# A change to a kernel

A Trainium2 kernel in raw Bass. Each change is traced through the code before it is run; then its result is given, and at the end why.

## The inputs

From the reference program:

~~~python
kernel_name = 'mk_cond_resid_d2_seqx_r2_08221c'
_drawn_inputs = setup_inputs
def setup_inputs(seed: int=0):
    np.random.seed(seed)
    _w = jnp.asarray
    def _rec_inputs():
        import jax
        import jax.numpy as jnp
        _rk = jax.random.key(seed)
        x = -0.0003929 + 0.9999 * jax.random.normal(jax.random.fold_in(_rk, 1), (4, 1024, 1024), jnp.float32)
        _lenS = 1024 - jax.random.randint(jax.random.fold_in(_rk, 7), (4,), 0, max(1, 1024 // 4) + 1, jnp.int32)
        _lenS2 = 1024 - jax.random.randint(jax.random.fold_in(_rk, 8), (4,), 0, max(1, 1024 // 4) + 1, jnp.int32)
        cond_2048 = 0.00782532 + 1.00527 * jax.random.normal(jax.random.fold_in(_rk, 11), (4, 1024), jnp.float32)
        return (x, cond_2048)
    x, cond_2048 = _rec_inputs()
    def _L0_cond_setup():
        import jax, jax.numpy as jnp
        import numpy as np
        HEADS = 16
        EPS = 1e-06
        def _rms_norm(x, g):
            xf = x.astype(jnp.float32)
            y = xf * jax.lax.rsqrt(jnp.mean(xf * xf, axis=-1, keepdims=True) + EPS)
            return y.astype(x.dtype) * g
        key = jax.random.key(seed)
        ks = jax.random.split(key, 6)
        b, n, dim, emb_dim = (4, 1024, 1024, 1024)
        d_head = dim // HEADS
        return {'x': jax.random.normal(ks[0], (b, n, dim), jnp.float32), 'emb': jax.random.normal(ks[1], (b, 1, emb_dim), jnp.float32), 'W_emb': jax.random.normal(ks[2], (emb_dim, 2 * dim), jnp.float32) * emb_dim ** (-0.5), 'b_emb': jnp.zeros((2 * dim,), jnp.float32), 'g_norm': jnp.ones((dim,), jnp.float32), 'W_qkv': jax.random.normal(ks[3], (dim, 3 * dim), jnp.float32) * dim ** (-0.5), 'g_q': jnp.ones((d_head,), jnp.float32), 'g_k': jnp.ones((d_head,), jnp.float32), 'W_out': jax.random.normal(ks[4], (dim, dim), jnp.float32) * dim ** (-0.5)}
    _L0_cond_all = _L0_cond_setup()
    _L0_cond_in = {k: v for k, v in _L0_cond_all.items() if k in ('W_emb', 'b_emb', 'g_norm', 'W_qkv', 'g_q', 'g_k', 'W_out')}
    del _L0_cond_all
    def _L1_cond_setup():
        import jax, jax.numpy as jnp
        import numpy as np
        key = jax.random.key(seed)
        k1, k2, k3 = jax.random.split(key, 3)
        B, L, D, K = (4, 2048, 1024, 4)
        x = jax.random.normal(k1, (B, L, D), dtype=jnp.float32)
        w = jax.random.normal(k2, (K, 1, D), dtype=jnp.float32) * 0.1
        b = jax.random.normal(k3, (D,), dtype=jnp.float32) * 0.1
        return {'x': x, 'w': w, 'b': b}
    _L1_cond_all = _L1_cond_setup()
    _L1_cond_in = {k: v for k, v in _L1_cond_all.items() if k in ('b',)}
    del _L1_cond_all
    return {'x': x, 'cond_2048': cond_2048, 'L0_cond_W_emb': _L0_cond_in['W_emb'], 'L0_cond_b_emb': _L0_cond_in['b_emb'], 'L0_cond_g_norm': _L0_cond_in['g_norm'], 'L0_cond_W_qkv': _L0_cond_in['W_qkv'], 'L0_cond_g_q': _L0_cond_in['g_q'], 'L0_cond_g_k': _L0_cond_in['g_k'], 'L0_cond_W_out': _L0_cond_in['W_out'], 'L1_cond_b': _L1_cond_in['b']}
def setup_inputs(seed=0):
    import zlib
    import numpy as np
    out = dict(_drawn_inputs(seed))
    spreads = {'L0_cond_b_emb': (0.0, 0.1),
     'L0_cond_g_norm': (1.0, 0.578),
     'L0_cond_g_q': (1.0, 0.6),
     'L0_cond_g_k': (1.0, 0.6)}
    factors = {}
    for name, (base, spread) in spreads.items():
        noise = np.random.default_rng([zlib.crc32(name.encode()), seed]).standard_normal(out[name].shape)
        drawn = base * np.exp(spread * noise) if base else spread * noise
        out[name] = jnp.asarray(drawn.astype(out[name].dtype))
    for name, factor in factors.items():
        out[name] = (out[name] * factor).astype(out[name].dtype)
    return out
~~~

## The kernel

This version passes the check below. Parts that the changes do not touch are left out, as marked.

~~~python
from contextlib import ExitStack
import numpy as np
import concourse.bass as bass
from concourse import mybir
P = 128
F32 = mybir.dt.float32
F16 = mybir.dt.float16
U32 = mybir.dt.uint32
I32 = mybir.dt.int32
ALU = mybir.AluOpType
ACT = mybir.ActivationFunctionType
AX = mybir.AxisListType
RMAX = bass.bass_isa.ReduceOp.max
EPS = 1e-6
DH = 64
# ... lines 16 to 18 left out
QKV_DOWN = 2.0 ** -16
# ... lines 20 to 23 left out
def need(eng, sem, count):
    if isinstance(count, int) and count <= 0:
        return
    eng.wait_ge(sem, count)
def dims(x, W_qkv):
    B, N, D = x.shape
    K = D // P
    assert N == D and K == 8 and B >= 3 and W_qkv.shape == (D, 3 * D)
    return B, N, D, K
def bass_cond_attention_conv(nc, x, cond, W_emb, b_emb, g_norm, W_qkv, g_q, g_k, W_out, b_conv, out):
    B, N, D, K = dims(x, W_qkv)
    U = B * K
    with ExitStack() as ctx:
        def sb(name, shape, dt):
            return ctx.enter_context(nc.sbuf_tensor(name, shape, dt))
        const = dict(
            eye32=sb("eye32", [P, P], F32), eye16=sb("eye16", [P, P], F16),
# ... lines 41 to 45 left out
            carry=sb("carry", [P, U], F32),
            g_qk=sb("g_qk", [P, DH], F32),
            l_scale=sb("l_scale", [P, 1], F32),
            taps=sb("taps", [P, B, K], F32), conv_b=sb("conv_b", [P, K], F32),
# ... lines 50 to 53 left out
        o_dram = nc.dram_tensor("o_dram", [B * (K // 2) * K, P, 4 * P], F16, kind="Internal").ap()
# ... lines 55 to 57 left out
def prepare(nc, const, w_dram, mod_dram, x, cond, W_emb, b_emb, g_norm, W_qkv, g_q, g_k, W_out, b_conv):
    B, N, D, K = dims(x, W_qkv)
    NE = 2 * D // 512
    rows = B * K + 4 * K
    row_embb, row_g, row_cb = B * K, B * K + 2 * K, B * K + 3 * K
    with ExitStack() as ctx:
# ... lines 64 to 67 left out
        def sem(name):
            return ctx.enter_context(nc.semaphore(name))
# ... lines 70 to 169 left out
            nc.gpsimd.tensor_copy(const["eye16"][:], const["eye32"][:]).then_inc(eyed, 1)
# ... lines 171 to 175 left out
        def _(act):
            act.wait_ge(wo_scaled, 1)
            for c in range(K):
                nc.scalar.activation(const["wo"][:, c, 0, :], wo_raw[:, c, :], ACT.Copy,
                                     scale=wo_top[:, 3:4]).then_inc(wo_hi, 1)
            for c in range(K):
# ... lines 182 to 184 left out
                for j in range(3):
                    nc.scalar.activation(by_head(c, 0, j), raw_by_head(c, j), ACT.Copy,
                                         scale=wq_inv[:, c:c + 1]).then_inc(wq_hi, 1)
# ... lines 188 to 193 left out
            nc.tensor.transpose(ps_s[:, 0:rows], small[:], const["eye32"][0:rows, 0:rows]).then_inc(small_t, 1)
# ... lines 195 to 308 left out
            step(nc.vector.tensor_copy(const["taps"][:], smallT[:, 0:B * K].rearrange("p (b c) -> p b c", c=K)))
            step(nc.vector.tensor_scalar(const["taps"][:, B - 1, :], const["taps"][:, B - 1, :], 1.0, None, ALU.add))
            step(nc.vector.tensor_copy(const["conv_b"][:], smallT[:, row_cb:rows]))
def main(nc, const, w_dram, mod_dram, xn_dram, o_dram, x, W_qkv, out):
    B, N, D, K = dims(x, W_qkv)
    U = B * K
    NS = 2 * K
    HN = N // 2
    KH = K // 2
    NG = K // 2
    QG = 2 * P
    TAPS = B
    H = TAPS - 1
    INV_UP = 2.0 ** 22
    x_t = x.rearrange("b n d -> (b n) d")
    out_t = out.rearrange("b n d -> (b n) d")
    with ExitStack() as ctx:
# ... lines 326 to 329 left out
        def sem(name):
            return ctx.enter_context(nc.semaphore(name))
        w_sb = sb("w_sb", [P, K, 2, 6 * DH], F16)
        xn_sb = sb("xn_sb", [P, K, 2 * K, P], F16)
        stage = sb("stage", [P, 2, 2 * KH, 3 * DH], F32)
        x_in = sb("x_in", [P, D], F32)
# ... lines 336 to 345 left out
        oT = sb("oT", [P, QG], F32)
        oT_pair = sb("oT_pair", [P, 2, QG], F16)
        oT_in = sb("oT_in", [P, K, 2, QG], F16)
        xr = sb("xr", [P, 2, HN], F32)
        eye_x = sb("eye_x", [P, P], F32)
        one = sb("one", [P, 1], F32)
        y_now = sb("y_now", [P, 2], F32)
        yT = sb("yT", [P, 4, H + QG], F32)
        ends = sb("ends", [P, K, H], F32)
        acc = sb("acc", [P, 4, QG], F32)
        pair = sb("pair", [P, 2, D], F16)
        pairT = sb("pairT", [P, 2 * K, P], F16)
        rows = sb("rows", [P, 2, D], F32)
# ... lines 359 to 364 left out
        scores = psum("scores", [P, 2, N], F32)
        values = psum("values", [P, 512], F32)
        proj = psum("proj", [P, 2, 512], F32)
        misc = psum("misc", [P, 512], F32)
        gate = sem("gate")
        w_in = [sem(f"w_in{i}") for i in range(4)]
        xn_in = [sem(f"xn_in{i}") for i in range(K)]
# ... lines 372 to 378 left out
        x_mod = sem("x_mod")
        x_hi = sem("x_hi")
        x_lo = sem("x_lo")
        xT_in = sem("xT_in")
        x_st = sem("x_st")
        qkv_mm = sem("qkv_mm")
        qkv_ev = sem("qkv_ev")
        h_sq = sem("h_sq")
        h_ss = sem("h_ss")
# ... lines 388 to 391 left out
        h_lo = sem("h_lo")
        v_hi = sem("v_hi")
        v_lo = sem("v_lo")
        h_tr = sem("h_tr")
        h_ev = sem("h_ev")
# ... lines 397 to 400 left out
        exp_done = sem("exp_done")
# ... lines 402 to 413 left out
        o_hi = sem("o_hi")
        o_low = sem("o_low")
        o_st = sem("o_st")
# ... lines 417 to 423 stand in the diff
        op_mm = sem("op_mm")
        y_ev = sem("y_ev")
        halo = sem("halo")
        cv = sem("cv")
        f_tr = sem("f_tr")
        f_ev = sem("f_ev")
        f_st = [sem(f"f_st{i}") for i in range(2)]
        block = ctx.enter_context(nc.Block())
        quarters = (
            ((0, 0, 4), (1, 0, 3)),
            ((1, 3, 4), (2, 0, 4), (3, 0, 1)),
            ((3, 1, 4), (4, 0, 4)),
            ((5, 0, 4), (6, 0, 2)),
# ... lines 437 to 439 left out
        def in_units(unit, eng, load_rows=None):
            for u in range(U):
                if load_rows and u % K == 0 and u // K + 1 < B:
                    load_rows(u // K + 1)
# ... lines 444 to 457 stand in the diff
            return isinstance(u, int)
        @block.sync
        def _(sp):
# ... lines 461 to 467 left out
            def load_x(v):
                need(sp, x_lo, v)
                passed()
                sp.wait_ge(h_ss, 2 * (v - K) + 2)
                passed()
                sp.dma_start(x_in[:], x_t[bass.ds(v * P, P), :]).then_inc(x_ld, 16)
            def transpose_x(v, pair_, xT_, done):
                sp.wait_ge(x_lo, v + 1)
                passed()
                sp.dma_start_transpose(xT_, pair_.rearrange("p a n -> p (a n)")).then_inc(done, 16)
            def store_xn(v):
# ... lines 479 to 482 left out
                sp.dma_start(xn_dram[bass.ds(v - K, 1)].rearrange("a p n -> (a p) n"),
                             pairT[:].rearrange("p c n -> p (c n)")).then_inc(x_st, 16)
            def keep_xn(v):
                sp.wait_ge(xn_in[K - 1], 16 * (v // K + 1))
                sp.wait_ge(xT_in, 16 * (v - K))
                sp.sem_inc(xT_in, 16)
                sp.wait_ge(x_st, 16 * (v - K))
                sp.sem_inc(x_st, 16)
# ... lines 491 to 497 left out
            def load_xn(b, t):
                sp.wait_ge(qkv_mm, K * (b * K - 1) + t + 1)
                sp.wait_ge(x_st, 16 * ((b - 1) * K + t + 1))
                sp.dma_start(xn_sb[:, t].rearrange("p c n -> p (c n)"), xn_dram[(b - 1) * K + t]
                             ).then_inc(xn_in[t], 16)
# ... lines 503 to 509 left out
            def store_o(u, g):
                sp.wait_ge(o_low, NG * u + g + 1)
                passed()
                sp.dma_start(o_dram[bass.ds((u // K) * (NG * K) + g * K + u % K, 1)].rearrange("a p n -> (a p) n"),
                             oT_pair[:].rearrange("p s n -> p (s n)")).then_inc(o_st, 16)
            def load_oT(T):
                need(sp, op_mm, 2 * T)
                passed()
                sp.wait_ge(o_st, 16 * (NG * (T + K - 1) + 2))
                passed()
                sp.dma_start(oT_in[:].rearrange("p c s n -> p c (s n)"),
                             o_dram[bass.ds(T * (K // 2), K)].rearrange("c p n -> p c n")).then_inc(oT_ld, 16)
            def x_block(T, par):
                return x_t[bass.ds((T - par) * P, QG), par * HN:(par + 1) * HN].rearrange("(a p) n -> p a n", p=P)
            def load_xr(T, par):
                need(sp, op_mm, 2 * T)
                passed()
                sp.dma_start(xr[:], x_block(T, par)).then_inc(xr_ld, 16)
            def store_out(T, par, hh):
                sp.wait_ge(f_ev, 2 * T + hh + 1)
# ... lines 530 to 548 stand in the diff
                batch_ends = static(u) and u // K + 1 < B
                direct = batch_ends and u % K == K - 1
# ... lines 551 to 565 stand in the diff
                    if p == 1:
                        if begun:
                            store_o(u - 1, 2)
                        if outs and not last:
                            load_xr(T, par)
                    if p == 2:
                        if xs and direct:
                            transpose_x(v, pair, xn_sb[:, K - 1], xn_in[K - 1])
                        elif xs:
                            if begun:
                                sp.wait_ge(x_st, 16 * u)
                                passed()
                            transpose_x(v, pair, pairT[:], xT_in)
                    if p == 3:
                        if fins:
                            store_out(T - 1, 1 - par, 0)
                        if begun:
                            store_o(u - 1, 3)
                        if xs and direct:
                            keep_xn(v)
                        elif xs:
# ... lines 587 to 598 stand in the diff
                    if p == 6:
                        if xs and not (static(u) and v + 1 >= U):
                            load_x(v + 1)
                        if more:
                            load_w(w + 1, 2)
# ... lines 604 to 610 stand in the diff
            for v in range(K):
                sp.dma_start(first_x[v], x_t[v * P:(v + 1) * P, :]).then_inc(first_x_ld[v], 16)
                if v == 0:
# ... lines 614 to 616 left out
            for v in range(K):
                transpose_x(v, first_pair[v % 4], xn_sb[:, v], xn_in[v])
            for i in range(4):
                load_w(1, i)
            load_x(K)
# ... lines 622 to 643 stand in the diff
        def _(pe):
            def score(u, p, par):
                need(pe, exp_done, slot(u, 2 * p))
                if p == 0:
                    pe.wait_ge(h_ev, 3 * u + 2)
                    pe.wait_ge(k_ev, u + 1)
                if p == KH:
                    pe.wait_ge(h_ev, 3 * u + 3)
# ... lines 652 to 661 left out
            def attend(u, g, par, part):
                n = NG * u + g
                if part == 0:
                    pe.wait_ge(inv_ev, n + 1)
                    if g == 0:
                        pe.wait_ge(v_lo, 2 * u + 2)
                    for i in range(4):
                        pe.wait_ge(pT_in[4 * (g % 2) + i], 16 * (2 * u + g // 2 + 1))
                for c in range(part * KH, (part + 1) * KH):
                    for i, j in ((0, 0), (1, 0), (0, 1)):
                        for h in range(2):
                            first = 4 * (g % 2) + h
# ... lines 674 to 690 left out
            def project(w, t, q0, q1, fins=None):
                if q0 == 0:
# ... lines 693 to 695 left out
                    if fins is not None and t < 2:
                        pe.wait_ge(y_ev, 2 * fins + t + 1)
                    if static(w) and w % K == 0:
                        pe.wait_ge(xn_in[t], 16 * (w // K + 1))
# ... lines 700 to 705 left out
                if q1 == 4:
                    last.then_inc(qkv_mm, 1)
            def stacks(w, hf, j, bank, free):
                pe.wait_ge(h_hi, 2 * w + hf + 1)
                pe.wait_ge(h_lo, 2 * w + hf + 1)
                need(pe, *free)
                f16_bank = bank.bitcast(F16).rearrange("p (a n) -> p a n", a=2)
                for a in range(2):
                    for t in range(KH):
# ... lines 715 to 749 stand in the diff
                last = u + 1 == U
                for p in range(K):
# ... lines 752 to 754 left out
                    elif p % 2 == 0 and begun:
# ... lines 756 to 766 left out
                    if outs and p >= 5 and not last:
                        free0 = ((oT_ld, 8 * (T - par) + 16), (xr_ld, 16 * (T + 1)), (eye_done, T - par + 2),
                                 (qkv_ev, K * w + 7) if qkv else (y_ev, 2 * T - 1))
                        free1 = ((h_ev, 3 * w + 2) if qkv else (y_ev, 2 * T),)
                        if p == 5:
                            out_product(T, par, 0, 0, oT_in, xr, free0)
# ... lines 773 to 788 stand in the diff
                    if fins and p == 1:
                        out_transposes(T - 1, 0, (k_ev, u + 1))
                    if fins and p == 4:
                        out_transposes(T - 1, 1, (f_ev, 2 * T - 1))
# ... lines 793 to 801 left out
            stacks(0, 0, 0, misc[:], (qkv_ev, 0))
            stacks(0, 0, 1, proj[:, 1, :], (qkv_ev, K))
            stacks(0, 1, 1, misc[:], (h_ev, 1))
# ... lines 805 to 825 stand in the diff
                s = 2 * p + h
                act.wait_ge(bias_done, slot(u, s) + 1)
                need(act, lo_done, slot(u, s) - 1)
                if s % 4 == 0:
                    need(act, inv_done, NG * u + s // 4 - 7)
                nc.scalar.activation(prob[:, h, :], scores[:, h, :], ACT.Exp, bias=bias[:, s:s + 1],
                                     scale=const["l_scale"][:, 0:1],
                                     accum_out=total[:, par * NS + s:par * NS + s + 1]).then_inc(exp_done, 1)
            def high(u, p, h):
                s = 2 * p + h
                act.wait_ge(exp_done, slot(u, s) + 1)
                need(act, pT_in[(s + 4) % 8], 16 * (2 * u + (s + 4) // 8))
                nc.scalar.activation(p_pair[:, s % 4, 0, :], prob[:, h, :], ACT.Copy).then_inc(hi_done, 1)
            def read_projection(w, t):
                hf = t // KH
                act.wait_ge(qkv_mm, K * w + t + 1)
# ... lines 842 to 844 left out
                nc.scalar.activation(stage[:, hf, 2 * (t % KH):2 * (t % KH) + 2, :],
                                     proj[:, t % 2, 0:6 * DH].rearrange("p (h n) -> p h n", h=2), ACT.Copy,
                                     scale=QKV_DOWN).then_inc(qkv_ev, 1)
            def squares(w, hf, free):
# ... lines 849 to 851 left out
                nc.scalar.activation(square[:].rearrange("p (t n) -> p t n", n=2 * DH),
                                     stage[:, hf, :, 0:2 * DH], ACT.Square).then_inc(h_sq, 1)
# ... lines 854 to 861 left out
            def high_values(w, par, hf):
                act.wait_ge(qkv_ev, K * w + (hf + 1) * KH)
                need(act, pv_done, NG * (w - 1))
                nc.scalar.activation(v_pair[:, par, 2 * KH * hf:2 * KH * (hf + 1), 0:DH],
                                     stage[:, hf, :, 2 * DH:3 * DH], ACT.Copy).then_inc(v_hi, 1)
            def read_stacks(w, par, hf, j, count, bank, done=h_ev):
                act.wait_ge(h_tr, 4 * w + count + 1)
                nc.scalar.activation(stack[:, par, 2 * j:2 * j + 2, hf * HN:(hf + 1) * HN],
                                     bank.bitcast(F16).rearrange("p (a n) -> p a n", a=2),
                                     ACT.Copy).then_inc(done, 1)
            def x_square(v, i, ring, buffer, loaded, dump, free):
                act.wait_ge(*loaded)
# ... lines 874 to 877 left out
            def x_high(v, buffer, pair_, free):
                act.wait_ge(x_mod, v + 1)
                need(act, *free)
                nc.scalar.activation(pair_[:, 0], buffer, ACT.Copy).then_inc(x_hi, 1)
            def inverse_rows(u, g):
                n = NG * u + g
                act.wait_ge(inv_tr, n + 1)
                need(act, all_mm, n)
                nc.scalar.activation(inv_row[:], inv_bank, ACT.Copy).then_inc(inv_ev, 1)
            def read_inverses(u, g):
                n = NG * u + g
                act.wait_ge(all_mm, n + 1)
                need(act, o_done, n)
                nc.scalar.activation(inv_all[:], values[:, QG:2 * QG], ACT.Copy,
                                     scale=1.0 / INV_UP).then_inc(all_ev, 1)
# ... lines 893 to 900 stand in the diff
                nc.scalar.activation(eye_x[:], const["eye32"][:], ACT.Copy,
                                     scale=y_now[:, 1:2]).then_inc(eye_done, 2)
# ... lines 903 to 915 stand in the diff
                last = u + 1 == U
                for p in range(K):
                    if last and p == 2:
# ... lines 919 to 927 stand in the diff
                        inverse_rows(u - 1, 3)
                    if p == 0:
                        if fins:
                            read_y(T - 1, T + par, 1)
# ... lines 932 to 1010 left out
            squares(0, 1, (h_ss, 1))
            read_stacks(0, 0, 0, 0, 0, misc[:])
            read_stacks(0, 0, 0, 1, 1, proj[:, 1, :])
            high_halves(0, 1)
            read_stacks(0, 0, 1, 1, 2, misc[:], k_ev)
# ... lines 1016 to 1037 stand in the diff
        def _(pool):
            def half_power(w, hf):
                pool.wait_ge(h_ms, 2 * w + hf + 1)
                need(pool, h_n, 2 * (2 * w + hf))
                nc.gpsimd.tensor_tensor(rs[:], ms[:], const["power"][:, 0:4 * KH], ALU.pow).then_inc(h_pw, 1)
            def half_low(w, hf):
# ... lines 1044 to 1049 left out
                last.then_inc(h_lo, 1)
            def low_values(w, par, hf):
                pool.wait_ge(v_hi, 2 * w + hf + 1)
                vp = v_pair[:, par, 2 * KH * hf:2 * KH * (hf + 1), :]
                nc.gpsimd.tensor_tensor(vp[:, :, DH:2 * DH], stage[:, hf, :, 2 * DH:3 * DH], vp[:, :, 0:DH],
                                        ALU.subtract).then_inc(v_lo, 1)
# ... lines 1056 to 1059 left out
                                        ALU.pow).then_inc(x_pw, 1)
            def x_low(v, buffer, pair_):
                pool.wait_ge(x_hi, v + 1)
# ... lines 1063 to 1069 stand in the diff
                for p in range(K):
                    if p == 0 and xs:
                        x_power(v, par, 2)
# ... lines 1073 to 1104 left out
        def _(dve):
# ... lines 1106 to 1114 left out
            def low(u, p, h):
                s = 2 * p + h
                dve.wait_ge(hi_done, slot(u, s) + 1)
                nc.vector.tensor_tensor(p_pair[:, s % 4, 1, :], prob[:, h, :], p_pair[:, s % 4, 0, :],
                                        ALU.subtract).then_inc(lo_done, 1)
            def read_keys(w, par):
                dve.wait_ge(h_tr, 4 * w + 3)
                nc.vector.tensor_copy(stack[:, par, 2:4, HN:2 * HN],
                                      misc[:].bitcast(F16).rearrange("p (a n) -> p a n", a=2)).then_inc(k_ev, 1)
            def sums(w, hf):
                n = 2 * w + hf
                dve.wait_ge(h_sq, n + 1)
                nc.vector.tensor_reduce(ms[:], square[:].rearrange("p (t d) -> p t d", d=DH), axis=AX.X,
                                        op=ALU.add).then_inc(h_ss, 1)
                dve.wait_ge(h_ss, n + 1)
# ... lines 1130 to 1151 left out
            def x_shift(v, buffer):
                dve.wait_ge(x_mul, v + 1)
                nc.vector.tensor_tensor(buffer, buffer, rows[:, 1], ALU.add).then_inc(x_mod, 1)
            def invert(u, g, par):
                n = NG * u + g
                dve.wait_ge(exp_done, slot(u, 4 * g) + 4)
# ... lines 1158 to 1164 left out
                nc.vector.scalar_tensor_tensor(out=inv_pair[:, g % 2, :, 2:4], in0=one_, scalar=INV_UP,
                                               in1=inv_pair[:, g % 2, :, 0:2], op0=ALU.mult,
                                               op1=ALU.subtract).then_inc(inv_done, 1)
            def scale_values(u, g):
# ... lines 1169 to 1172 left out
                nc.vector.tensor_tensor(oT[:], values[:, 0:QG], inv_all[:], ALU.mult).then_inc(o_done, 1)
            def set_scale(T):
                need(dve, y_ev, 2 * T)
                need(dve, eye_done, T)
                for i, name in enumerate(("y_scale", "back")):
                    nc.vector.tensor_scalar(y_now[:, i:i + 1], one[:], const[name][:, bass.ds(T, 1)], None,
                                            ALU.mult).then_inc(y_set, 1)
            def convolve(T, par, hh, i):
# ... lines 1181 to 1202 stand in the diff
                begun = not (static(u) and u == 0)
                last = u + 1 == U
                for p in range(K):
# ... lines 1206 to 1224 left out
                    if p == 3 and fins:
                        convolve(T - 1, 1 - par, 1, 1)
                    if p == 4 and qkv:
                        normalise(w, 0)
                    if p == 5 and qkv:
# ... lines 1230 to 1237 stand in the diff
                        convolve(T, par, 0, 0)
                    elif p == 7 and qkv:
                        read_keys(w, 1 - par)
# ... lines 1241 to 1260 left out
            for hf in range(2):
                sums(0, hf)
                normalise(0, hf)
# ... lines 1264 to 1274 stand in the diff
def kernel(**inputs):
    import numpy as _np
    import concourse.bacc as _bacc
# ... lines 1278 to 1289 left out
~~~

## The check

Each version is built for the chip and then run in the instruction-level simulator with its race detector on. The run must end, and the outputs must be finite and agree with the reference within bounds. A version can fail by a data race, a semaphore race, a deadlock, NaN or inf, wrong values, a read of memory that it has not written, or a refusal by the build. The simulator fills memory that was never written with NaN and refuses most reads of bytes that still belong to an earlier tile. The race detector takes semaphore waits and drains, with what follows from them, as order. Queue order serves between TensorE's matmuls and transposes, except in the row-tile case below; on another engine it does not order a compute instruction's write after an earlier compute instruction's read, whatever the distance. It also counts as data races, when nothing orders them, two engines on one PSUM bank and 32-partition quadrant, reads included; two matmuls from different row tiles of one tiling mode into one bank and quadrant; and two Pool instructions in which different Q7 cores both read or both write the same 16 partitions, the cores being counted from each operand's start partition. A wait on an engine's compute instruction covers its earlier compute instructions. Most reads of SBUF or PSUM bytes last written under another tensor's name are refused, padding included.

## Change 1, to the kernel above

~~~diff
--- before.py
+++ after.py
@@ -417,7 +417,9 @@
         oT_ld = sem("oT_ld")
         last_oT_ld = [sem(f"last_oT_ld{i}") for i in range(NG)]
         xr_ld = sem("xr_ld")
-        last_xr_ld = [sem(f"last_xr_ld{i}") for i in range(3)]
+        last_xr_ld = [sem(f"last_xr_ld{i}") for i in range(K + 1)]
+        op_first = sem("op_first")
+        y_first = sem("y_first")
         one_done = sem("one_done")
         y_set = sem("y_set")
         eye_done = sem("eye_done")
@@ -444,14 +446,29 @@
                 unit(u, u % 2, qkv=u + 1 < U, xs=u + K < U, outs=u >= K, fins=u > K)
         last_oT = [xn_sb[:, 2 * i:2 * i + 2].rearrange("p a c n -> p (a c n)").rearrange(
             "p (c s n) -> p c s n", c=K, s=2) for i in range(NG)]
-        last_xr = [w_sb[:].rearrange("p c s n -> p (c s n)").bitcast(F32)[:, i * D:(i + 1) * D].rearrange(
-            "p (a n) -> p a n", a=2) for i in range(3)]
+        w_f32 = w_sb[:].rearrange("p c s n -> p (c s n)").bitcast(F32)
+        last_xr = [x_.rearrange("p (a n) -> p a n", a=2) for x_ in (
+            pairT[:].rearrange("p c n -> p (c n)").bitcast(F32),
+            rows[:, 0], rows[:, 1], pair[:].rearrange("p a n -> p (a n)").bitcast(F32), x_in[:],
+            w_f32[:, 0:D], w_f32[:, D:2 * D], w_f32[:, 2 * D:3 * D],
+            xr[:].rearrange("p a n -> p (a n)"))]
+        stage_f32 = stage[:].rearrange("p a t n -> p (a t n)")
+        last_yT = stage_f32[:, 0:4 * (H + QG)].rearrange("p (m n) -> p m n", m=4)
+        last_acc = stage_f32[:, 4 * (H + QG):4 * (H + 2 * QG)].rearrange("p (m n) -> p m n", m=4)
         first_x = [pT[:, i].rearrange("p c n -> p (c n)").bitcast(F32) for i in range(K)]
         first_pair = [p_pair[:, i] for i in range(4)]
         square = x_in
         inv_bank = values[0:4, QG:QG + P].bitcast(F16)
-        def fin(hh):
-            return acc[:, 2 * hh:2 * hh + 2, :].rearrange("p m n -> p (m n)")
+        def odd_tail(T):
+            return static(T) and T >= U - K - 1 and T % 2 == 1
+        def yT_of(T):
+            return last_yT if odd_tail(T) else yT[:]
+        def acc_of(T):
+            return last_acc if odd_tail(T) else acc[:]
+        def fin(T, hh):
+            return acc_of(T)[:, 2 * hh:2 * hh + 2, :].rearrange("p m n -> p (m n)")
+        def o_half(u, g, i):
+            return last_oT[g][:, K - 1, i] if u == U - 1 else oT_pair[:, i]
         def slot(u, s):
             return NS * u + s
         def static(u):
@@ -530,19 +547,29 @@
                 passed()
                 cols = (4 * par + 2 * hh) * P
                 sp.dma_start(out_t[bass.ds((T - par) * P, QG), cols:cols + QG].rearrange("(a p) n -> p a n", p=P),
-                             fin(hh).rearrange("p (a n) -> p a n", a=2)).then_inc(f_st[hh], 16)
+                             fin(T, hh).rearrange("p (a n) -> p a n", a=2)).then_inc(f_st[hh], 16)
             def load_last_oT(g):
-                sp.wait_ge(o_st, 16 * (NG * (U - 1) + g + 1))
+                sp.wait_ge(o_st, 16 * (NG * (U - 2) + g + 1))
                 sp.wait_ge(qkv_mm, K * U)
-                sp.dma_start(last_oT[g].rearrange("p c s n -> p c (s n)"),
-                             o_dram[((B - 1) * NG + g) * K:((B - 1) * NG + g + 1) * K].rearrange("c p n -> p c n")
-                             ).then_inc(last_oT_ld[g], 16)
+                first = ((B - 1) * NG + g) * K
+                sp.dma_start(last_oT[g][:, 0:K - 1].rearrange("p c s n -> p c (s n)"),
+                             o_dram[first:first + K - 1].rearrange("c p n -> p c n")).then_inc(last_oT_ld[g], 16)
             def load_last_xr(i):
-                T = U - K + i
-                sp.wait_ge(qkv_mm, K * U)
-                if i >= 3:
-                    sp.wait_ge(op_mm, 2 * (T - 2))
-                sp.dma_start(last_xr[i % 3], x_block(T, i % 2)).then_inc(last_xr_ld[i % 3], 16)
+                T = U - K - 1 + i
+                if i == 0:
+                    sp.wait_ge(x_st, 16 * (U - K))
+                elif i < 3:
+                    sp.wait_ge(x_mod, U)
+                elif i == 3:
+                    sp.wait_ge(xn_in[K - 1], 16 * B)
+                elif i == 4:
+                    sp.wait_ge(h_ss, 2 * U)
+                    sp.wait_ge(x_lo, U)
+                elif i < 8:
+                    sp.wait_ge(qkv_mm, K * U)
+                else:
+                    sp.wait_ge(op_mm, 2 * (U - K - 1))
+                sp.dma_start(last_xr[i], x_block(T, T % 2)).then_inc(last_xr_ld[i], 16)
             def unit(u, par, qkv, xs, outs, fins):
                 w, v, T = u + 1, u + K, u - K
                 more = qkv and not (static(u) and u + 2 >= U)
@@ -551,15 +578,15 @@
                 begun = not (static(u) and u == 0)
                 last = u + 1 == U
                 for p in range(K):
-                    if last and p == 0:
-                        load_xr(T, par)
                     for h in range(2):
                         if p:
                             transpose_p(u, 2 * p - 2 + h)
                         elif begun:
                             transpose_p(u - 1, NS - 2 + h)
-                    if last and p == 0:
-                        for i in range(3):
+                    if u + 2 == U and p == 7:
+                        load_last_xr(0)
+                    if last:
+                        for i in ((1,), (), (2,), (), (3,), (4,), (5,), (6,))[p]:
                             load_last_xr(i)
                     if p == 0 and outs and par == 0:
                         load_oT(T)
@@ -587,12 +614,11 @@
                             store_xn(v)
                     if p == 6 and fins:
                         store_out(T - 1, 1 - par, 1)
-                    if last and p == 6:
-                        load_last_oT(0)
-                    if last and p == 7:
-                        store_out(T, par, 0)
+                    if last and p in (1, 3, 5):
+                        load_last_oT(p // 2)
+                    if p == 5 and not last:
+                        store_o(u, 0)
                     if p == 5:
-                        store_o(u, 0)
                         if more:
                             load_w(w + 1, 0)
                             load_w(w + 1, 1)
@@ -604,7 +630,8 @@
                     if p == 7:
                         if more:
                             load_w(w + 1, 3)
-                        store_o(u, 1)
+                        if not last:
+                            store_o(u, 1)
                     if batch_ends and u % K == K - 2:
                         for t in ((), (), (0, 1), (2, 3), (4,), (5, 6), (), ())[p]:
                             load_xn(u // K + 1, t)
@@ -622,22 +649,12 @@
             in_units(unit, sp, load_rows)
             for h in range(2):
                 transpose_p(U - 1, NS - 2 + h)
-            load_last_oT(1)
-            load_last_xr(3)
-            store_out(U - K - 1, 1, 1)
-            store_o(U - 1, 2)
-            load_last_oT(2)
-            store_out(U - K, 0, 0)
-            load_last_xr(4)
-            store_out(U - K, 0, 1)
-            store_o(U - 1, 3)
             load_last_oT(3)
-            for i in range(1, K):
-                T = U - K + i
-                if 5 <= i + 4 < K:
-                    load_last_xr(i + 4)
+            for i in range(7, K + 1):
+                load_last_xr(i)
+            for T in range(U - K - 1, U):
                 for hh in range(2):
-                    store_out(T, i % 2, hh)
+                    store_out(T, T % 2, hh)
             for hh in range(2):
                 sp.wait_ge(f_st[hh], 16 * U)
         @block.tensor
@@ -715,35 +732,47 @@
                         last = nc.tensor.transpose(f16_bank[:, a, t * P:(t + 1) * P], qk_pair[:, j, a, t, :],
                                                    const["eye16"][:])
                 last.then_inc(h_tr, 1)
-            def out_product(T, par, hh, i, oT_, xr_, free):
+            def out_product(T, par, hh, i, oT_, xr_, free, c0=0, c1=K):
                 m = 4 * par + 2 * hh + i
-                if i == 0:
-                    for wait in free:
-                        need(pe, *wait)
+                for wait in free:
+                    need(pe, *wait)
                 dst = proj[:, hh, i * QG:(i + 1) * QG]
-                for c in range(K):
+                for c in range(c0, c1):
                     for a, b in ((0, 0), (0, 1), (1, 0)):
                         nc.tensor.matmul(dst, const["wo"][:, c, b, m * P:(m + 1) * P], oT_[:, c, a, :],
-                                         start=(c == 0 and a == b == 0), stop=False)
+                                         start=(c == 0 and a == b == 0 and c1 == K), stop=False)
+                if c1 < K:
+                    return
                 for a in range(2):
                     last = nc.tensor.matmul(dst[:, a * P:(a + 1) * P], xr_[:, a, (2 * hh + i) * P:(2 * hh + i + 1) * P],
-                                            eye_x[:], start=False, stop=(a == 1))
+                                            eye_x[:], start=False, stop=(a == 1 and (c0 == 0 or i == 1)))
                 if i == 1:
                     last.then_inc(op_mm, 1)
+                elif T == U - 1 and hh == 1:
+                    last.then_inc(op_first, 1)
             def out_transposes(T, hh, free):
                 pe.wait_ge(cv, 16 * T + 8 * (hh + 1))
                 need(pe, *free)
                 for a in range(2):
                     for i in range(2):
                         last = nc.tensor.transpose(misc[:, (2 * a + i) * P:(2 * a + i + 1) * P],
-                                                   acc[:, 2 * hh + i, a * P:(a + 1) * P], const["eye32"][:])
+                                                   acc_of(T)[:, 2 * hh + i, a * P:(a + 1) * P], const["eye32"][:])
                 last.then_inc(f_tr, 1)
-            def tail_product(i, hh):
-                T = U - K + i
-                loaded = ((last_oT_ld[i // 2], 16), (last_xr_ld[i % 3], 16 * (i // 3 + 1)), (eye_done, U - K + 2))
+            def tail_transposes(T, hh):
+                out_transposes(T, hh, (f_ev, 2 * T + hh))
+            def tail_begin(hh, i):
+                T, par = U - K, 0
+                if i == 0:
+                    need(pe, y_ev, 2 * T + hh - 1)
+                    nc.tensor.matmul(proj[:, hh, :], const["eye16"][0:4, 0:P],
+                                     const["eye16"][0:4, 8:9].to_broadcast([4, 2 * QG]), start=True, stop=False)
+                out_product(T, par, hh, i, last_oT[0], None, ((last_oT_ld[0], 16),), 0, K - 1)
+            def tail_product(i, hh, c0=0):
+                T, g = U - K + i, i // 2
+                free = ((last_oT_ld[g], 16), (o_low, NG * (U - 1) + g + 1), (last_xr_ld[i + 1], 16),
+                        (eye_done, U - K + 2), (y_ev, 2 * T + hh - 1))
                 for m in range(2):
-                    out_product(T, i % 2, hh, m, last_oT[i // 2], last_xr[i % 3],
-                                loaded + ((y_ev, 2 * T + hh - 1),))
+                    out_product(T, i % 2, hh, m, last_oT[g], last_xr[i + 1], free if m == 0 else (), c0)
             def unit(u, par, qkv, xs, outs, fins):
                 w, T = u + 1, u - K
                 begun = not (static(u) and u == 0)
@@ -773,16 +802,13 @@
                             out_product(T, par, 0, 1, oT_in, xr, ())
                         else:
                             out_product(T, par, 1, p - 6, oT_in, xr, free1)
-                    if last and p in (1, 3):
-                        loaded = ((oT_ld, 8 * (T - par) + 16), (xr_ld, 16 * (T + 1)), (eye_done, T - par + 2))
+                    if last and p < 4:
                         hh = p // 2
-                        free = (h_ev, 3 * U) if hh == 0 else (y_ev, 2 * T)
-                        for i in range(2):
-                            out_product(T, par, hh, i, oT_in, xr, loaded + (free,))
-                    if last and p == 6:
-                        out_transposes(T, 0, (f_ev, 2 * T))
-                    if last and p >= 6:
-                        tail_product(0, p - 6)
+                        out_product(T, par, hh, p % 2, oT_in, last_xr[0],
+                                    ((oT_ld, 8 * (T - par) + 16), (last_xr_ld[0], 16), (eye_done, T - par + 2),
+                                     (y_ev, 2 * T) if hh else (h_ev, 3 * U)))
+                    elif last:
+                        tail_begin((p - 4) // 2, p % 2)
                     if qkv and outs and p == 5:
                         stacks(w, 0, 0, misc[:], (f_ev, 2 * T if fins else 0))
                         stacks(w, 0, 1, proj[:, 1, :], (qkv_ev, K * w + 8))
@@ -805,21 +831,25 @@
             stacks(0, 1, 0, proj[:, 0, :], (qkv_ev, K - 1))
             in_units(unit, pe)
             attend(U - 1, 2, 1, 1)
-            out_transposes(U - K - 1, 1, (f_ev, 2 * (U - K) - 1))
+            for hh in range(2):
+                tail_product(0, hh, K - 1)
             tail_product(1, 0)
             inverses(U - 1, 3)
+            tail_transposes(U - K - 1, 0)
             tail_product(1, 1)
-            out_transposes(U - K, 0, (f_ev, 2 * (U - K)))
+            tail_transposes(U - K - 1, 1)
             attend(U - 1, 3, 1, 0)
+            tail_transposes(U - K, 0)
             attend(U - 1, 3, 1, 1)
-            out_transposes(U - K, 1, (f_ev, 2 * (U - K) + 1))
             for i in range(2, K):
                 T = U - K + i
-                for hh in range(2):
-                    tail_product(i, hh)
-                    out_transposes(T - 1, hh, (f_ev, 2 * T - 2 + hh))
+                tail_product(i, 0)
+                tail_transposes(T - 2, 1)
+                tail_product(i, 1)
+                tail_transposes(T - 1, 0)
+            tail_transposes(U - 2, 1)
             for hh in range(2):
-                out_transposes(U - 1, hh, (f_ev, 2 * U - 2 + hh))
+                tail_transposes(U - 1, hh)
         @block.scalar
         def _(act):
             def exponent(u, p, h, par):
@@ -893,8 +923,11 @@
             def o_high(u, g):
                 n = NG * u + g
                 act.wait_ge(o_done, n + 1)
-                need(act, o_st, 16 * n)
-                nc.scalar.activation(oT_pair[:, 0], oT[:], ACT.Copy).then_inc(o_hi, 1)
+                if u == U - 1:
+                    act.wait_ge(qkv_mm, K * U)
+                else:
+                    need(act, o_st, 16 * n)
+                nc.scalar.activation(o_half(u, g, 0), oT[:], ACT.Copy).then_inc(o_hi, 1)
             def scaled_eye(T):
                 act.wait_ge(y_set, T + 2)
                 need(act, op_mm, 2 * T)
@@ -903,13 +936,23 @@
             def read_y(T, scales, hh):
                 act.wait_ge(y_set, scales)
                 act.wait_ge(op_mm, 2 * T + hh + 1)
-                need(act, cv, 16 * (T - 1) + 8 * (hh + 1))
-                nc.scalar.activation(yT[:, 2 * hh:2 * hh + 2, H:H + QG],
+                if T == U - K - 1:
+                    act.wait_ge(h_lo, 2 * U)
+                    act.wait_ge(v_lo, 2 * U)
+                else:
+                    need(act, cv, 16 * (T - (2 if static(T) and T >= U - K else 1)) + 8 * (hh + 1))
+                nc.scalar.activation(yT_of(T)[:, 2 * hh:2 * hh + 2, H:H + QG],
                                      proj[:, hh, :].rearrange("p (m n) -> p m n", m=2), ACT.Copy,
                                      scale=y_now[:, 0:1]).then_inc(y_ev, 1)
+            def read_last_y(i):
+                T = U - 1
+                act.wait_ge(*((op_first, 1), (op_mm, 2 * U))[i])
+                act.wait_ge(cv, 16 * (T - 1))
+                nc.scalar.activation(yT_of(T)[:, 2 + i, H:H + QG], proj[:, 1, i * QG:(i + 1) * QG], ACT.Copy,
+                                     scale=y_now[:, 0:1]).then_inc((y_first, y_ev)[i], 1)
             def read_out(T, hh):
                 act.wait_ge(f_tr, 2 * T + hh + 1)
-                nc.scalar.activation(fin(hh), misc[:], ACT.Copy).then_inc(f_ev, 1)
+                nc.scalar.activation(fin(T, hh), misc[:], ACT.Copy).then_inc(f_ev, 1)
             def unit(u, par, qkv, xs, outs, fins):
                 w, v, T = u + 1, u + K, u - K
                 begun = not (static(u) and u == 0)
@@ -919,9 +962,6 @@
                         read_y(T, T - par + 2, 0)
                     if last and p == 4:
                         read_y(T, T - par + 2, 1)
-                    if last and p == 7:
-                        read_out(T, 0)
-                        read_y(U - K, U - K + 2, 0)
                     if p % 2 == 1 and p >= 3:
                         inverse_rows(u, (p - 3) // 2)
                     elif p == 1 and begun:
@@ -1016,22 +1056,29 @@
             read_stacks(0, 0, 1, 0, 3, proj[:, 0, :])
             high_values(0, 0, 1)
             in_units(unit, act)
+            scales = U - K + 2
             read_inverses(U - 1, 2)
-            read_y(U - K, U - K + 2, 1)
+            read_y(U - K, scales, 0)
+            read_y(U - K, scales, 1)
             o_high(U - 1, 2)
+            read_y(U - K + 1, scales, 0)
+            inverse_rows(U - 1, 3)
+            read_out(U - K - 1, 0)
+            read_y(U - K + 1, scales, 1)
             read_out(U - K - 1, 1)
-            read_y(U - K + 1, U - K + 2, 0)
-            inverse_rows(U - 1, 3)
-            read_y(U - K + 1, U - K + 2, 1)
             read_out(U - K, 0)
             read_inverses(U - 1, 3)
-            read_out(U - K, 1)
             o_high(U - 1, 3)
-            for i in range(2, K):
-                T = U - K + i
-                for hh in range(2):
-                    read_y(T, U - K + 2, hh)
-                    read_out(T - 1, hh)
+            for T in range(U - K + 2, U):
+                read_y(T, scales, 0)
+                read_out(T - 2, 1)
+                if T + 1 < U:
+                    read_y(T, scales, 1)
+                else:
+                    read_last_y(0)
+                    read_last_y(1)
+                read_out(T - 1, 0)
+            read_out(U - 2, 1)
             for hh in range(2):
                 read_out(U - 1, hh)
         @block.gpsimd
@@ -1063,7 +1110,7 @@
                 nc.gpsimd.tensor_tensor(pair_[:, 1], buffer, pair_[:, 0], ALU.subtract).then_inc(x_lo, 1)
             def o_lower(u, g):
                 pool.wait_ge(o_hi, NG * u + g + 1)
-                nc.gpsimd.tensor_tensor(oT_pair[:, 1], oT[:], oT_pair[:, 0], ALU.subtract).then_inc(o_low, 1)
+                nc.gpsimd.tensor_tensor(o_half(u, g, 1), oT[:], o_half(u, g, 0), ALU.subtract).then_inc(o_low, 1)
             def unit(u, par, qkv, xs, outs, fins):
                 w, v = u + 1, u + K
                 begun = not (static(u) and u == 0)
@@ -1181,22 +1228,27 @@
                 n = 4 * T + 2 * hh + i
                 m = 2 * hh + i
                 c = 4 * par + m
-                dve.wait_ge(y_ev, 2 * T + hh + 1)
-                need(dve, f_st[hh], 16 * T)
+                y_, acc_ = yT_of(T), acc_of(T)
+                if T == U - 1 and m == 2:
+                    dve.wait_ge(y_first, 1)
+                else:
+                    dve.wait_ge(y_ev, 2 * T + hh + 1)
+                if T != U - K - 1:
+                    need(dve, f_st[hh], 16 * (T - 1 if static(T) and T >= U - K else T))
                 need(dve, halo, 2 * n)
-                nc.vector.tensor_scalar(yT[:, m, 0:H], ends[:, c, :], const["carry"][:, bass.ds(T, 1)], None,
+                nc.vector.tensor_scalar(y_[:, m, 0:H], ends[:, c, :], const["carry"][:, bass.ds(T, 1)], None,
                                         ALU.mult).then_inc(halo, 1)
                 for k in range(TAPS - 1, -1, -1):
                     if k == TAPS - 1:
-                        nc.vector.tensor_scalar(acc[:, m, :], yT[:, m, k:k + QG], const["taps"][:, k, c:c + 1],
+                        nc.vector.tensor_scalar(acc_[:, m, :], y_[:, m, k:k + QG], const["taps"][:, k, c:c + 1],
                                                 const["conv_b"][:, c:c + 1], ALU.mult, ALU.add).then_inc(cv, 1)
                         dve.wait_ge(halo, 2 * n + 1)
-                        nc.vector.tensor_copy(ends[:, c, :], yT[:, m, QG:QG + H]).then_inc(halo, 1)
+                        nc.vector.tensor_copy(ends[:, c, :], y_[:, m, QG:QG + H]).then_inc(halo, 1)
                         dve.wait_ge(halo, 2 * n + 2)
                     else:
                         dve.wait_ge(cv, 4 * n + TAPS - 1 - k)
-                        nc.vector.scalar_tensor_tensor(out=acc[:, m, :], in0=yT[:, m, k:k + QG],
-                                                       scalar=const["taps"][:, k, c:c + 1], in1=acc[:, m, :],
+                        nc.vector.scalar_tensor_tensor(out=acc_[:, m, :], in0=y_[:, m, k:k + QG],
+                                                       scalar=const["taps"][:, k, c:c + 1], in1=acc_[:, m, :],
                                                        op0=ALU.mult, op1=ALU.add).then_inc(cv, 1)
             def unit(u, par, qkv, xs, outs, fins):
                 w, v, T = u + 1, u + K, u - K
@@ -1230,8 +1282,6 @@
                         sums(w, 1)
                     if p == 6 and qkv and not outs:
                         normalise(w, 1)
-                    if last and p >= 4:
-                        convolve(T, par, p // 2 - 2, p % 2)
                     if last and p == 5:
                         set_scale(U - K)
                     if p == 7 and outs and not last:
@@ -1264,11 +1314,11 @@
             in_units(unit, dve)
             invert(U - 1, 3, 1)
             scale_values(U - 1, 2)
-            for T in range(U - K, U):
+            for T in range(U - K - 1, U):
                 for hh in range(2):
                     for i in range(2):
                         convolve(T, T % 2, hh, i)
-                if T == U - K + 1:
+                if T == U - K:
                     scale_values(U - 1, 3)
 _INS = ["x", "cond_2048", "L0_cond_W_emb", "L0_cond_b_emb", "L0_cond_g_norm", "L0_cond_W_qkv",
         "L0_cond_g_q", "L0_cond_g_k", "L0_cond_W_out", "L1_cond_b"]
~~~

### Trace

1. Hunks in order.
- Semaphores: `last_xr_ld` grows from 3 to `K + 1` = 9; `op_first` and `y_first` are new.
- Views: `last_xr` has nine x buffers (`pairT`, `rows`, `pair`, `x_in`, three slices of `w_sb`, `xr`). `last_yT` and `last_acc` are cut from `stage`. `yT_of`, `acc_of`, `fin(T, hh)` and `o_half` choose a buffer.
- SP: `load_last_oT` loads 7 of 8 chunks; `load_last_xr` gets per-buffer waits; `store_o` for u = 31 is gone; the tail stores run T = 23..31.
- PE: `out_product` gains `c0, c1`; `tail_begin` is new; the tail is reordered; T = 31 increments `op_first`.
- ACT: `o_high` writes xn_sb for u = 31; `read_y` waits change; `read_last_y` is new; the tail is reordered.
- Pool: `o_lower` writes `o_half`.
- DVE: `convolve` picks buffers, and its `f_st` wait is relaxed; T = 23 moves to the tail.

2. Constants: B = 4, K = 8, U = 32, NG = 4, QG = 256, H = 3. `stage` holds 2·8·192 = 3072 floats. `last_yT` takes 4·259 = 1036 and `last_acc` ends at 4·515 = 2060, so both fit. Each `last_oT` is 2·16·128 = 4096 = 8·2·256 elements. Each `last_xr` view is 1024 floats; `w_sb` gives 8·2·384/2 = 3072 floats, exactly three. Shapes close.

3. Is `stage` still read when T = 23 writes it? `read_y` for T = 23 waits `h_lo` 64 and `v_lo` 64. `low_values` waits `v_hi`, so ACT's earlier `high_values` read is behind `v_lo`; the key and query part ends in `h_lo`. The body of `half_low` is left out, so its own waits are not visible. DVE writes `last_acc` only after `y_ev`, which follows those waits. Closed on the printed lines.

4. Does the last unit's O path lose an order? u = 31 writes `last_oT[g][:, 7, i]`, and the DMA writes chunks 0..6, so the bytes are disjoint. ACT waits `qkv_mm` 256, the last projection read of `xn_sb`. PE's completing product waits `o_low` 124 + g + 1, and Pool waited `o_hi` before that. `load_last_oT(g)` needs `o_st` 16·(120 + g + 1): u = 30's store of group g, issued at or before p = 3 of u = 31. For g = 1 the load is at p = 3, after u = 30's store at p = 7. The waits of `scale_values` are left out.

5. `tail_begin` opens bank `proj[:, hh]` with `eye16[0:4, 8:9]`, which is zero in rows 0..3, broadcast over 512 columns with `start=True`. Seven chunks then add with `start=False` into both halves. The Trainium skill's PSUM page says such matmuls accumulate where the bit is set, and this first matmul sets all 512 columns. The wait `y_ev` 47 (hh = 0) or 48 (hh = 1) is T = 23's evacuation of that bank. Later `tail_product(0, hh, K - 1)` adds chunk 7 and x. Closed.

6. Does the tail lock? PE's `tail_product(1, 0)` waits `y_ev` 49, which is ACT's `read_y(24, .., 0)`, needing `op_mm` 49 and `cv` 360. `read_y(25, .., 0)` needs `cv` 376, from DVE's convolve(23), placed after `scale_values(31, 2)`. `tail_transposes(23, 1)` needs `f_ev` 47, and ACT reaches `read_out(23, 0)` after `inverse_rows(31, 3)`, whose PE transposes come earlier. `read_y(25, .., 1)` needs `op_mm` 52, issued before `tail_transposes(23, 1)`. No cycle in the printed order.

7. Are yT and acc alternated properly? T = 24 uses the main buffers after T = 22: `cv` 16·22 + 8(hh + 1), and `f_st` 16·23. T = 25 uses `last_acc` after T = 23: `f_st` 16·24. The counts name the right store. However, store 24 waits only `f_ev`, not the completion of store 23, so two stores can be in flight on `f_st[hh]`. The DMA page warns that two DMAs sharing one semaphore can fill a count early. Before the change, `f_st` 16·T kept one in flight. This leaves a possible semaphore race, and with it a possible overwrite of `last_acc` while store 23 reads it. Whether the detector treats SP's stores as one ordered stream is not shown. The suspicion stays open.

8. Is `last_xr[8]` = `xr` free? Its load waits `op_mm` 48, and unit 31 reads `last_xr[0]` rather than `xr`, so it is. The slices of `w_sb` wait `qkv_mm` 256. Closed.

9. Final block, T = 31, hh = 1. `tail_product(7, 1)` calls `out_product` for m = 0 with `free`, then for m = 1 with `()`. The m = 0 call ends in `last.then_inc(op_first, 1)`. The m = 1 call immediately writes `proj[:, 1, 256:512]` with 24 matmuls on o and 2 on x.

10. What does ACT do at that time? `read_last_y(0)` waits `op_first` 1 and `cv` 480, then reads `proj[:, 1, 0:256]`. `proj` is [P, 2, 512] F32, so `proj[:, 1]` is 2048 bytes per partition: a single bank. The two column halves share that bank in all four quadrants.

11. Does a wait put PE's m = 1 matmuls after that read, or the read after them? PE's `free` for m = 1 is empty, and nothing on PE waits `y_first`; only DVE does. ACT's `op_first` comes from the m = 0 half alone; `op_mm` 64 is waited only by `read_last_y(1)`, later. `cv` 480 finishes convolve(29), which PE already waited for in `tail_transposes(29, 1)` before this product, so it does not delay ACT past m = 1. The read and the writes are unordered.

12. The PSUM page says a TensorE write and a ScalarE read of one bank and quadrant collide even at disjoint columns. The check counts this as a data race.

13. Forecast: the bank conflict at T = 31 between `read_last_y(0)` and the second half of `tail_product(7, 1)` has no ordering wait on any schedule. The shared `f_st` count from T = 24 on is met earlier but depends on how stores are treated, so it ranks second. The version is expected to fail with a PSUM bank data race.

Verdict before the run: it fails with a data race (chance of passing: 4 in 100).

### Result

The version failed with a semaphore race.

~~~text
SemaphoreRace: SP (I-4643) increments semaphore 231:f_st1 from 368 to 384 and is not ordered after DVE (I-41729)'s wait for it >= 368, which can be met by SP (I-4608) (incremented it to 368) and also by this update: on hardware the wait may pass after either.
~~~

## Trying a fix

Step 7 found this: `f_st1` is `f_st[1]`; DVE's 368 is 16·23 in `convolve(24)`, met by store 22, while store 23 makes it 384. SP must wait for each preceding tail store. The unreported conflict of steps 9 to 12 needs PE's wait on `y_first`.

~~~diff
--- before.py
+++ after.py
@@ -655,4 +655,5 @@
             for T in range(U - K - 1, U):
                 for hh in range(2):
+                    sp.wait_ge(f_st[hh], 16 * T)
                     store_out(T, T % 2, hh)
             for hh in range(2):
@@ -773,5 +774,6 @@
                         (eye_done, U - K + 2), (y_ev, 2 * T + hh - 1))
                 for m in range(2):
-                    out_product(T, i % 2, hh, m, last_oT[g], last_xr[i + 1], free if m == 0 else (), c0)
+                    later = ((y_first, 1),) if T == U - 1 and hh == 1 else ()
+                    out_product(T, i % 2, hh, m, last_oT[g], last_xr[i + 1], free if m == 0 else later, c0)
             def unit(u, par, qkv, xs, outs, fins):
                 w, T = u + 1, u - K
~~~

Each tail store now follows the increments that DVE's earlier wait counts, so it cannot race with that wait. The alternate buffers stay. PE starts the last half only after ACT has read the first; ACT needs `op_first` 1 and `cv` 480, both supplied earlier, so no cycle appears. The counts stay unchanged. A hidden fault in the reordered tail or in left-out waits is the main remaining risk. Chance of passing: 80 in 100.

The patched version passed the check.

The run confirms both hunks together; it tested neither alone, and the patched version was not run on a chip. The patch cures the reported race. "Step 7 found this" is too broad: step 7 suspected store 24, not store 23. "each preceding tail store" also misses that the first new wait is for store 22, which the last unit issues.

Two stores of one `hh` no longer overlap; a semaphore per buffer could keep them in flight. The wait on `y_first` gives up PE's overlap with ACT's first read.

## Why change 1 failed

An increment that a wait did not count is safe if ordered after the wait or after the increments that it counted. Before the change every `convolve(T)` waited for 16·T, so store T came after that wait.

A chip can be harmed too (not run). The Trainium skill's DMA page says that two DMAs in flight on one semaphore can fill a count early; `convolve(24)` could then overwrite `acc` while store 22 still reads it.

The trace in hindsight. Step 7 reached the mechanism but not the reported wait. For T = 24 it accepted "The counts name the right store" and asked about in-flight stores only for T = 25 and store 24. The same question at T = 24 shows that store 23 can meet the wait, because `if T != U - K - 1` removes T = 23's wait.

It then left the suspicion open over whether SP's stores are "one ordered stream". The message closes that for the detector, and the DMA page closes it for the chip: completion is not FIFO per issuing engine.

Step 13 ranked it below the PSUM conflict although it called it met earlier. It is as unordered as that conflict, and it comes first.

Step 8 misread a count: the load of `xr` waits `op_mm` for `2 * (U - K - 1)`, which is 46, not 48. 46 is the end of T = 22's product, the last that reads `xr` before this load, so its conclusion holds.

The conflict of steps 9 to 12 stands on the printed code: `op_first` releases ACT's read of a bank that PE goes on writing. The message does not report it. The patched version orders PE's second half behind that read through `y_first`, and no run shows the conflict by itself.

To carry over. When a wait on a DMA semaphore is relaxed or skipped for some iterations, list for each remaining wait every later increment of that semaphore, and check that each is ordered after the wait or after the increments that it counted, not only that the count names the right store.
